# A change to a kernel

A Trainium2 kernel in Tile for eight cores. Each change is traced through the code before it is run; then its result is given, and at the end why.

## The inputs

From the reference program:

~~~python
kernel_name = 'mk_seq_preln_d1_jaxref_r8_29f8b2'
~~~

The reference program's inputs, by name, type and shape, before any split over the cores:

~~~text
L0_attn_x: bfloat16 [32, 256, 128]
L0_attn_in_proj_w: bfloat16 [512, 128]
L0_attn_conv_w: bfloat16 [256, 256, 4]
L0_attn_conv_b: bfloat16 [256]
L0_attn_dt_w: bfloat16 [256, 256]
L0_attn_dt_b: bfloat16 [256]
L0_attn_A_log: bfloat16 [256, 16]
L0_attn_D: bfloat16 [256]
L0_attn_B_w: bfloat16 [16, 256]
L0_attn_C_w: bfloat16 [16, 256]
L0_attn_out_w: bfloat16 [128, 256]
L0_ffn_sg_w: bfloat16 [256, 128]
L0_ffn_su_w: bfloat16 [256, 128]
L0_ffn_sd_w: bfloat16 [128, 256]
L0_ffn_router_w: bfloat16 [8, 128]
L0_ffn_routing_bias: bfloat16 [8]
L0_ffn_wg: bfloat16 [8, 256, 128]
L0_ffn_wu: bfloat16 [8, 256, 128]
L0_ffn_wd: bfloat16 [8, 128, 256]
~~~

## The kernel

This version passes the check below.

~~~python
import contextlib
import concourse.bass as bass
from concourse import mybir
from concourse.masks import make_identity
F32 = mybir.dt.float32
FR = mybir.dt.float32r
BF = mybir.dt.bfloat16
F16 = mybir.dt.float16
ALU = mybir.AluOpType
ACT = mybir.ActivationFunctionType
ENG = mybir.EngineType
PSUM = bass.MemoryType.PSUM
DRAM = bass.MemoryType.DRAM
GB = (1, 2, 1)
B0 = (0, 1, 3)
NG = len(GB)
S = 256
NS = 16
LOOK = 11
def input_shard_spec():
    return {"L0_attn_x": (("core_a", "core_b", "hbm"), None, None)}
def kernel(tc, ins, outs):
    nc = tc.nc
    out = outs[0]
    g_ = lambda n: ins["L0_attn_" + n]
    f_ = lambda n: ins["L0_ffn_" + n]
    x = g_("x")
    st = contextlib.ExitStack()
    with st:
        cp = st.enter_context(tc.tile_pool(name="const", bufs=1))
        wp = st.enter_context(tc.tile_pool(name="work", bufs=3))
        dp = st.enter_context(tc.tile_pool(name="dram", bufs=1, space=DRAM))
        psy = st.enter_context(tc.tile_pool(name="psy", bufs=2, space=PSUM))
        psb = st.enter_context(tc.tile_pool(name="psb", bufs=2, space=PSUM))
        psa = st.enter_context(tc.tile_pool(name="psa", bufs=1, space=PSUM))
        psm = st.enter_context(tc.tile_pool(name="psm", bufs=3, space=PSUM))
        def ps(name="pm", dt=F32, n=512):
            return psm.tile([128, n], dt, name=name, tag="pm")
        xs = [cp.tile([128, GB[g], 2, 128], BF, name=f"xs{g}") for g in range(NG)]
        def load_x(g):
            nc.sync.dma_start(out=xs[g][:].rearrange("k b p d -> k b (p d)"),
                              in_=x[B0[g]:B0[g] + GB[g]].rearrange("b (k p) d -> k b (p d)", p=2))
        cwb = wp.tile([128, 2, 2, 1024], BF, name="cwb", tag="wb", bufs=1)
        cw = cwb[:, 0]
        win = cp.tile([128, 4, 128], BF, name="win")
        dtw = cp.tile([128, 2, 256], BF, name="dtw")
        bcw = cp.tile([16, 2, 256], BF, name="bcw")
        alog = cp.tile([128, 2, NS], BF, name="alog")
        vec = cp.tile([128, 3, 2], BF, name="vec")
        outw = cp.tile([128, 256], BF, name="outw")
        rwn = cp.tile([8, 128], BF, name="rwn")
        rb = cp.tile([128, 8], BF, name="rb")
        wn = cp.tile([128, 3, 9, 256], BF, name="wn", tag="wn")
        cwsrc = g_("conv_w")[:, :, :].rearrange("(o p) i k -> p o (i k)", p=128)
        nc.scalar.dma_start(out=cwb[:, 0, 0], in_=cwsrc[:, 0])
        nc.sync.dma_start(out=cwb[:, 0, 1], in_=cwsrc[:, 1])
        nc.scalar.dma_start(out=win[:], in_=g_("in_proj_w")[:, :].rearrange("(o p) d -> p o d", p=128))
        load_x(0)
        nc.scalar.dma_start(out=dtw[:], in_=g_("dt_w")[:, :].rearrange("(o p) i -> p o i", p=128))
        nc.sync.dma_start(out=bcw[:, 0], in_=g_("B_w")[:, :])
        nc.sync.dma_start(out=bcw[:, 1], in_=g_("C_w")[:, :])
        with nc.allow_non_contiguous_dma(reason="small"):
            for i, n in enumerate(("conv_b", "dt_b", "D")):
                nc.gpsimd.dma_start(out=vec[:, i, :], in_=g_(n)[:].rearrange("(o p) -> p o", p=128))
        nc.sync.dma_start(out=alog[:], in_=g_("A_log")[:, :].rearrange("(o p) n -> p o n", p=128))
        def late_loads():
            for g in range(1, NG):
                load_x(g)
            nc.sync.dma_start(out=outw[:], in_=g_("out_w")[:, :])
            wgn = wn[:, 0].rearrange("p e (o h) -> p e o h", o=2)
            wun = wn[:, 1].rearrange("p e (o h) -> p e o h", o=2)
            wdn = wn[:, 2]
            nc.sync.dma_start(out=rwn[:], in_=f_("router_w")[:, :])
            nc.sync.dma_start(out=rb[:], in_=f_("routing_bias")[:].unsqueeze(0).to_broadcast([128, 8]))
            nc.sync.dma_start(out=wgn[:, 8], in_=f_("sg_w")[:, :].rearrange("(o p) h -> p o h", p=128))
            nc.sync.dma_start(out=wun[:, 8], in_=f_("su_w")[:, :].rearrange("(o p) h -> p o h", p=128))
            nc.sync.dma_start(out=wdn[:, 8], in_=f_("sd_w")[:, :])
            nc.sync.dma_start(out=wgn[:, 0:8], in_=f_("wg")[:, :, :].rearrange("e (o p) h -> p e o h", p=128))
            nc.sync.dma_start(out=wun[:, 0:8], in_=f_("wu")[:, :, :].rearrange("e (o p) h -> p e o h", p=128))
            nc.sync.dma_start(out=wdn[:, 0:8], in_=f_("wd")[:, :, :].rearrange("e h i -> h e i"))
        idf = cp.tile([128, 128], F32, name="idf")
        make_identity(nc, idf[:])
        idb = cp.tile([128, 128], BF, name="idb")
        idh = cp.tile([128, 128], F16, name="idh")
        idr = cp.tile([128, 128], FR, name="idr")
        nc.vector.tensor_copy(idb[:], idf[:])
        nc.vector.tensor_copy(idr[:], idf[:])
        nc.vector.tensor_copy(idh[:], idf[:])
        ones1 = cp.tile([128, 512], BF, name="ones1")
        nc.vector.memset(ones1[:], 1.0)
        eps1 = cp.tile([128, 128], BF, name="eps1")
        nc.vector.memset(eps1[:], 1e-6 / 128)
        nhalf = cp.tile([128, 4], F32, name="nhalf")
        nc.gpsimd.memset(nhalf[:], -0.5)
        xT = [cp.tile([128, GB[g], S + 4], FR, name=f"xT{g}") for g in range(NG)]
        for g in range(NG):
            nc.gpsimd.memset(xT[g][:].bitcast(F32), 0.0)
        vecf = cp.tile([128, 3, 2], F32, name="vecf")
        nc.vector.tensor_copy(vecf[:], vec[:])
        dtb2 = cp.tile([128, 2], F32, name="dtb2")
        nc.vector.tensor_scalar(out=dtb2[:], in0=vecf[:, 1], scalar1=0.5, scalar2=None, op0=ALU.mult)
        A = cp.tile([128, 2, NS], F32, name="A")
        nc.scalar.activation(A[:], alog[:], ACT.Exp)
        nc.vector.tensor_scalar(out=A[:], in0=A[:], scalar1=-1.0, scalar2=None, op0=ALU.mult)
        diagD = cp.tile([128, 2, 128], FR, name="diagD")
        cwT = cwb[:, 1].rearrange("p a (k o) -> p a k o", k=4)
        Wc = cp.tile([128, 4, 256], FR, name="Wc")
        dtwT = cp.tile([128, 2, 256], FR, name="dtwT")
        wzT = cp.tile([128, 256], FR, name="wzT")
        bT = cp.tile([128, 2, 16], FR, name="bT")
        cT = cp.tile([128, 2, 128], FR, name="cT")
        nc.gpsimd.memset(cT[:].bitcast(F32), 0.0)
        def prep_mamba():
            cwv = cw.rearrange("p o (i k) -> p o i k", k=4)
            for it in range(2):
                pt = ps("pt", BF, 1024)
                for o in range(2):
                    for k in range(4):
                        c = (k * 2 + o) * 128
                        nc.tensor.transpose(pt[:, c:c + 128], cwv[:, o, it * 128:(it + 1) * 128, k], idb[:])
                d = cwT[:, it].rearrange("p k o -> p (k o)")
                nc.scalar.copy(out=d[:, 0:512], in_=pt[:, 0:512])
                nc.vector.tensor_copy(d[:, 512:1024], pt[:, 512:1024])
            for kk in range(2):
                pc = ps()
                for k2 in range(2):
                    k = kk * 2 + k2
                    for it in range(2):
                        nc.tensor.matmul(pc[:, k2 * 256:(k2 + 1) * 256], lhsT=win[:, it, :], rhs=cwT[:, it, k, :],
                                         start=(it == 0), stop=(it == 1))
                d = Wc[:, kk * 2:kk * 2 + 2].rearrange("p k o -> p (k o)")
                if kk == 0:
                    nc.scalar.copy(out=d, in_=pc[:])
                else:
                    nc.vector.tensor_copy(d, pc[:])
        def prep_mamba2():
            pt = ps("pt", BF, 1024)
            for it in range(2):
                for o in range(2):
                    c = (it * 2 + o) * 128
                    nc.tensor.transpose(pt[:, c:c + 128], dtw[:, o, it * 128:(it + 1) * 128], idb[:])
            for it in range(2):
                for s in range(2):
                    c = 512 + (it * 2 + s) * 16
                    nc.tensor.transpose(pt[:, c:c + 16], bcw[:, s, it * 128:(it + 1) * 128], idb[0:16, 0:16])
            nc.vector.tensor_copy(dtwT[:].rearrange("p a b -> p (a b)"), pt[:, 0:512])
            bcv = pt[:, 512:576].rearrange("p (a s n) -> p a s n", a=2, s=2)
            nc.scalar.copy(out=bT[:], in_=bcv[:, :, 0, :])
            nc.scalar.copy(out=cT[:, :, 0:16], in_=bcv[:, :, 1, :])
        def prep_z():
            pt = ps("pt", BF, 1024)
            for o in range(2):
                nc.tensor.transpose(pt[:, o * 128:128 + o * 128], win[:, 2 + o, :], idb[:])
            nc.scalar.copy(out=wzT[:], in_=pt[:, 0:256])
            for o in range(2):
                nc.vector.tensor_scalar(out=diagD[:, o, :], in0=idf[:], scalar1=vecf[:, 2, o:o + 1], scalar2=None, op0=ALU.mult)
        wgT = cp.tile([128, 9, 256], BF, name="wgT")
        wuT = cp.tile([128, 9, 256], BF, name="wuT")
        wdT = cp.tile([128, 9, 2, 128], BF, name="wdT")
        outwT = cp.tile([128, 2, 128], FR, name="outwT")
        rwT = cp.tile([128, 8], F32, name="rwT")
        def prep_ffn():
            pt = ps("pt", BF, 1024)
            for it in range(2):
                nc.tensor.transpose(pt[:, it * 128:it * 128 + 128], outw[:, it * 128:it * 128 + 128], idb[:])
            nc.tensor.transpose(pt[:, 256:264], rwn[:], idb[0:8, 0:8])
            nc.scalar.mul(out=outwT[:].rearrange("p a b -> p (a b)"), in_=pt[:, 0:256], mul=0.5)
            nc.scalar.copy(out=rwT[:], in_=pt[:, 256:264])
            yield
            for w_, dst in enumerate((wgT, wuT, wdT)):
                s3 = wn[:, w_].rearrange("p e (o h) -> p (e o) h", o=2)
                d2 = dst[:].rearrange("p e i -> p (e i)") if dst is not wdT else dst[:].rearrange("p e o h -> p (e o h)")
                for c0 in range(0, 18, 6):
                    pt = ps("pt", BF, 1024)
                    for i in range(6):
                        nc.tensor.transpose(pt[:, i * 128:(i + 1) * 128], s3[:, c0 + i, :], idb[:])
                    nc.scalar.copy(out=d2[:, c0 * 128:(c0 + 6) * 128], in_=pt[:, 0:768])
                    yield
        TT = [GB[g] * S for g in range(NG)]
        u = [cp.tile([128, 2, TT[g]], FR, name=f"u{g}") for g in range(NG)]
        dt = [cp.tile([128, 2, TT[g]], F32, name=f"dt{g}") for g in range(NG)]
        sz = [cp.tile([128, 2, TT[g]], F32, name=f"sz{g}") for g in range(NG)]
        dtuT = [cp.tile([128, 2 * GB[g], 256], FR, name=f"dtuT{g}") for g in range(NG)]
        BT = [cp.tile([128, 2 * GB[g], 16], F32, name=f"BT{g}") for g in range(NG)]
        drow = [dp.tile([16, TT[g]], F16, name=f"drow{g}") for g in range(NG)]
        dw = [dp.tile([8, TT[g]], F16, name=f"dw{g}") for g in range(NG)]
        mine = [cp.tile([128, GB[g], 2, 128], BF, name=f"mine{g}") for g in range(NG)]
        Cb = [None] * NG
        ev_all = []
        CQ = 2
        def layernorm(g, src, dst, name):
            nt = 2 * GB[g]
            stt = wp.tile([128, nt, 6], F32, name=f"st{name}", tag="st")
            mv = wp.tile([128, nt, 2], F32, name=f"mv{name}", tag="mv")
            for i in range(nt):
                nc.vector.bn_stats(out=stt[:, i, :], in_=src(i))
            for i in range(nt):
                nc.vector.bn_aggr(out=mv[:, i, :], in_=stt[:, i, :])
            rs = wp.tile([128, nt], F32, name=f"rs{name}", tag="rs")
            nc.vector.tensor_scalar(out=rs[:], in0=mv[:, :, 1], scalar1=1e-5, scalar2=None, op0=ALU.add)
            nc.gpsimd.tensor_tensor(out=rs[:], in0=rs[:], in1=nhalf[:, 0:nt], op=ALU.pow)
            yield
            for i in range(nt):
                nc.vector.tensor_scalar(out=dst[:, i, :], in0=src(i), scalar1=mv[:, i, 0:1], scalar2=rs[:, i:i + 1],
                                        op0=ALU.subtract, op1=ALU.mult)
            yield
        def front_x(g):
            nb, nt = GB[g], 2 * GB[g]
            xl = wp.tile([128, nt, 128], FR, name=f"xl{g}", tag="xl", bufs=1)
            yield from layernorm(g, lambda i: xs[g][:, i // 2, i % 2, :], xl, f"a{g}")
            pt = ps()
            for i in range(nt):
                nc.tensor.matmul(pt[:, i * 128:(i + 1) * 128], lhsT=xl[:, i, :], rhs=idr[:], start=True, stop=True)
            ptv = pt[:, 0:nt * 128].rearrange("d (b p k) -> d b k p", b=nb, p=2)
            nc.scalar.copy(out=xT[g][:, :, 4:S + 4].rearrange("d b (k p) -> d b k p", p=2), in_=ptv)
            yield
        def load_c(g):
            q = len(Cb[g])
            if q < NS // CQ:
                t = wp.tile([128, CQ, TT[g]], F16, name=f"Cb{g}_{q}", tag="Cb", bufs=6)
                nc.sync.dma_start(out=t[:], in_=drow[g][CQ * q:CQ * q + CQ, :].unsqueeze(0).to_broadcast([128, CQ, TT[g]]))
                Cb[g].append(t)
        def front(g):
            nb, nt, T = GB[g], 2 * GB[g], TT[g]
            for o in range(2):
                pu = ps()
                for k in range(4):
                    nc.tensor.matmul(pu[:, 0:T], lhsT=Wc[:, k, o * 128:(o + 1) * 128],
                                     rhs=xT[g][:, :, 1 + k:1 + k + S], start=(k == 0), stop=(k == 3))
                nc.scalar.activation(u[g][:, o, :], pu[:, 0:T], ACT.Identity, bias=vecf[:, 0, o:o + 1])
            yield
            dth = wp.tile([128, 2, T], F32, name=f"dth{g}", tag="t4", bufs=2)
            for o in range(2):
                pd = ps()
                for it in range(2):
                    nc.tensor.matmul(pd[:, 0:T], lhsT=dtwT[:, it, o * 128:(o + 1) * 128], rhs=u[g][:, it, :], start=(it == 0), stop=(it == 1))
                nc.scalar.activation(dth[:, o, :], pd[:, 0:T], ACT.Tanh, scale=0.5, bias=dtb2[:, o:o + 1])
            yield
            pb = ps()
            for i in range(nt):
                for it in range(2):
                    nc.tensor.matmul(pb[:, i * 16:(i + 1) * 16], lhsT=u[g][:, it, i * 128:(i + 1) * 128], rhs=bT[:, it, :],
                                     start=(it == 0), stop=(it == 1))
            nc.scalar.copy(out=BT[g][:].rearrange("p a n -> p (a n)"), in_=pb[:, 0:nt * 16])
            pc = ps()
            for it in range(2):
                nc.tensor.matmul(pc[:, 0:T], lhsT=cT[:, it, :], rhs=u[g][:, it, :], start=(it == 0), stop=(it == 1))
            crow = wp.tile([16, T], F16, name=f"crow{g}", tag="th", bufs=2)
            nc.scalar.copy(out=crow[:], in_=pc[0:16, 0:T])
            nc.sync.dma_start(out=drow[g][:], in_=crow[:])
            Cb[g] = []
            for q in range(2):
                load_c(g)
            yield
            for o in range(2):
                nc.vector.tensor_scalar(out=dth[:, o], in0=dth[:, o], scalar1=0.5, scalar2=0.5, op0=ALU.mult, op1=ALU.add)
                nc.vector.tensor_scalar(out=dt[g][:, o], in0=dth[:, o], scalar1=1e-4, scalar2=1.0, op0=ALU.max, op1=ALU.min)
            dtu = wp.tile([128, 2, T], FR, name=f"dtu{g}", tag="t4", bufs=2)
            for o in range(2):
                nc.vector.tensor_tensor(out=dtu[:, o], in0=dt[g][:, o], in1=u[g][:, o].bitcast(F32), op=ALU.mult)
            for o in range(2):
                nc.vector.memset(dt[g][:, o].rearrange("p (b t) -> p b t", t=S)[:, :, 0:1], 1e30)
            yield
            for h in range(nb):
                pt = ps()
                for i2 in range(2):
                    for o in range(2):
                        c = (i2 * 2 + o) * 128
                        nc.tensor.matmul(pt[:, c:c + 128], lhsT=dtu[:, o, (2 * h + i2) * 128:(2 * h + i2 + 1) * 128], rhs=idr[:],
                                         start=True, stop=True)
                nc.scalar.copy(out=dtuT[g][:, 2 * h:2 * h + 2, :].rearrange("p a d -> p (a d)"), in_=pt[:])
            yield
        def zpath(g):
            T = TT[g]
            for o in range(2):
                pz = ps()
                nc.tensor.matmul(pz[:, 0:T], lhsT=wzT[:, o * 128:(o + 1) * 128], rhs=xT[g][:, :, 4:S + 4], start=True, stop=True)
                th = wp.tile([128, T], F32, name="th", tag="th", bufs=2)
                nc.scalar.activation(th[:], pz[:, 0:T], ACT.Tanh, scale=0.5)
                nc.vector.scalar_tensor_tensor(out=sz[g][:, o, :], in0=th[:], scalar=1.0, in1=pz[:, 0:T], op0=ALU.add, op1=ALU.mult)
            yield
        def units(g):
            return [(g, n, o) for n in range(NS) for o in ((None,) if GB[g] == 1 else (0, 1))]
        allu = [q for g in range(NG) for q in units(g)]
        atile = {}
        def exp_unit(i):
            g, n, o = allu[i]
            t = wp.tile([128, 512], F32, name="a", tag="a", bufs=LOOK + 3)
            if o is None:
                for o2 in range(2):
                    nc.scalar.activation(t[:, o2 * S:(o2 + 1) * S], dt[g][:, o2, :], ACT.Exp, scale=A[:, o2, n:n + 1])
            else:
                nc.scalar.activation(t[:], dt[g][:, o, :], ACT.Exp, scale=A[:, o, n:n + 1])
            atile[i] = t
        diag = {}
        Yt = {}
        def diag_unit(g, n):
            nt = 2 * GB[g]
            t = wp.tile([128, nt, 128], FR, name="diag", tag="diag", bufs=4)
            nc.gpsimd.affine_select(out=t[:], in_=BT[g][:, :, n].unsqueeze(2).to_broadcast([128, nt, 128]), pattern=[[0, nt], [-1, 128]],
                                    compare_op=ALU.is_equal, fill=0.0, base=0, channel_multiplier=1)
            diag[(g, n)] = t
        def start_y(g):
            if GB[g] == 1:
                t = psy.tile([128, 512], F32, name=f"Y{g}", tag="Y")
                Yt[(g, None)] = t
                for o in range(2):
                    nc.tensor.matmul(t[:, o * S:(o + 1) * S], lhsT=diagD[:, o, :], rhs=u[g][:, o, :], start=(o == 0), stop=False,
                                     skip_group_check=True)
            else:
                for o in range(2):
                    t = psy.tile([128, 512], F32, name=f"Y{g}_{o}", tag="Y")
                    Yt[(g, o)] = t
                    nc.tensor.matmul(t[:], lhsT=diagD[:, o, :], rhs=u[g][:, o, :], start=True, stop=False, skip_group_check=True)
        pbt, hct = {}, {}
        DV = lambda i: i % 5 == 4
        def prod_b(i):
            g, n, o = allu[i]
            if (g, n) not in diag:
                diag_unit(g, n)
            dg = diag[(g, n)]
            pb = psb.tile([128, 512], F32, name="pb", tag="pb")
            pbt[i] = pb
            nc.tensor.matmul(pb[:], lhsT=eps1[:], rhs=ones1[:], start=True, stop=False, skip_group_check=True)
            c = 0
            for o2 in ((0, 1) if o is None else (o,)):
                for j in range(2 * GB[g]):
                    nc.tensor.matmul(pb[:, c:c + 128], lhsT=dtuT[g][:, j, o2 * 128:(o2 + 1) * 128], rhs=dg[:, j, :],
                                     start=False, stop=(c == 384), skip_group_check=True)
                    c += 128
        def scan_unit(i):
            g, n, o = allu[i]
            while len(Cb[g]) < min(NS // CQ, n // CQ + 4):
                load_c(g)
            dv = DV(i)
            h = wp.tile([128, 512], F16 if dv else F32, name="h", tag="h")
            nc.vector.tensor_tensor_scan(out=h[:], data0=atile.pop(i)[:], data1=pbt.pop(i)[:], initial=0.0, op0=ALU.mult, op1=ALU.add)
            hC = wp.tile([128, 512], F16 if dv else FR, name="hC", tag="hC", bufs=4)
            cb = Cb[g][n // CQ][:, n % CQ, :]
            eng = nc.vector if dv else nc.gpsimd
            if o is None:
                eng.tensor_tensor(out=hC[:].rearrange("p (o t) -> p o t", o=2), in0=h[:].rearrange("p (o t) -> p o t", o=2),
                                  in1=cb.unsqueeze(1).to_broadcast([128, 2, S]), op=ALU.mult)
            else:
                eng.tensor_tensor(out=hC[:], in0=h[:], in1=cb, op=ALU.mult)
            hct[i] = hC
        def add_y(i):
            g, n, o = allu[i]
            nc.tensor.matmul(Yt[(g, o)][:], lhsT=idh[:] if DV(i) else idr[:], rhs=hct.pop(i)[:], start=False, stop=(n == NS - 1), skip_group_check=True)
        def post(g):
            nb, nt, T = GB[g], 2 * GB[g], TT[g]
            tail = g == NG - 1
            yz = wp.tile([128, 2, nb, 2, 128], FR, name=f"yz{g}", tag="t4", bufs=2)
            for o in range(2):
                src = Yt[(g, None)][:, o * S:(o + 1) * S] if nb == 1 else Yt[(g, o)][:]
                nc.vector.tensor_tensor(out=yz[:, o].rearrange("q b p k -> q b k p"), in0=src.rearrange("q (b k p) -> q b k p", b=nb, p=2),
                                        in1=sz[g][:, o, :].rearrange("q (b k p) -> q b k p", b=nb, p=2), op=ALU.mult)
            yield
            px = ps()
            for i in range(nt):
                for o in range(2):
                    nc.tensor.matmul(px[:, i * 128:(i + 1) * 128], lhsT=yz[:, o, i // 2, i % 2, :], rhs=outwT[:, o, :],
                                     start=(o == 0), stop=(o == 1))
            x1 = wp.tile([128, nt, 128], F32, name=f"x1_{g}", tag="x1", bufs=2)
            nc.vector.tensor_tensor(out=x1[:].rearrange("k i d -> k (i d)"), in0=px[:, 0:nt * 128],
                                    in1=xs[g][:].rearrange("k b p d -> k (b p d)"), op=ALU.add)
            xt = wp.tile([128, nt, 128], F32, name=f"xt{g}", tag="xt", bufs=1)
            yield
            yield from layernorm(g, lambda i: x1[:, i, :], xt, f"b{g}")
            pt = ps()
            for i in range(nt):
                nc.tensor.transpose(pt[:, i * 128:(i + 1) * 128], xt[:, i, :], idf[:])
            xtF = wp.tile([128, T], F32, name=f"xtF{g}", tag="xtF", bufs=1)
            nc.vector.tensor_copy(xtF[:], pt[:, 0:T])
            xtT = wp.tile([128, T], F16, name=f"xtT{g}", tag="xtT", bufs=2)
            nc.scalar.copy(out=xtT[:], in_=pt[:, 0:T])
            pr = ps()
            for i in range(nt):
                nc.tensor.matmul(pr[:, i * 8:(i + 1) * 8], lhsT=xtF[:, i * 128:(i + 1) * 128], rhs=rwT[:], start=True, stop=True)
            lg = wp.tile([128, nt, 8], F32, name=f"lg{g}", tag="lg")
            nc.vector.tensor_tensor(out=lg[:], in0=pr[:, 0:nt * 8].rearrange("p (a b) -> p a b", b=8), in1=rb[:].unsqueeze(1).to_broadcast([128, nt, 8]), op=ALU.add)
            pp = wp.tile([128, nt, 8], F32, name=f"pp{g}", tag="pp")
            nc.scalar.activation(pp[:], lg[:], ACT.Tanh, scale=0.5)
            yield
            nc.vector.tensor_scalar(out=pp[:], in0=pp[:], scalar1=0.5, scalar2=0.5, op0=ALU.mult, op1=ALU.add)
            m8 = wp.tile([128, nt, 8], F32, name=f"m8{g}", tag="m8")
            for i in range(nt):
                nc.vector.max(out=m8[:, i, :], in_=pp[:, i, :])
            ssum = wp.tile([128, nt], F32, name=f"ssum{g}", tag="ssum")
            nc.vector.tensor_tensor(out=ssum[:], in0=m8[:, :, 0], in1=m8[:, :, 1], op=ALU.add)
            nc.vector.memset(m8[:, :, 2:8], -1.0)
            rep = wp.tile([128, nt, 8], F32, name=f"rep{g}", tag="rep")
            for i in range(nt):
                nc.vector.match_replace(out=rep[:, i, :], in_to_replace=m8[:, i, :], in_values=pp[:, i, :], imm_value=0.0)
            rsum = wp.tile([128, nt], F32, name=f"rsum{g}", tag="rsum")
            nc.vector.reciprocal(rsum[:], ssum[:])
            nc.vector.tensor_tensor(out=pp[:], in0=pp[:], in1=rep[:], op=ALU.subtract)
            wv = wp.tile([128, nt, 8], F16, name=f"wv{g}", tag="wv")
            nc.vector.tensor_tensor(out=wv[:], in0=pp[:], in1=rsum[:].unsqueeze(2).to_broadcast([128, nt, 8]), op=ALU.mult)
            yield
            xw = {}
            if not tail:
                pw = ps("pw", F16, 1024)
                for i in range(nt):
                    nc.tensor.transpose(pw[0:8, i * 128:(i + 1) * 128], wv[:, i, :], idh[:])
                wrow = wp.tile([8, T], F16, name=f"wrow{g}", tag="wrow", bufs=1)
                nc.scalar.copy(out=wrow[:], in_=pw[0:8, 0:T])
                nc.sync.dma_start(out=dw[g][:], in_=wrow[:])
                wb = wp.tile([128, 8, T], F16, name=f"wb{g}", tag="wb", bufs=1)
                for q in range(2):
                    nc.sync.dma_start(out=wb[:, 4 * q:4 * q + 4, :], in_=dw[g][4 * q:4 * q + 4, :].unsqueeze(0).to_broadcast([128, 4, T]))
            def scale(e):
                t = wp.tile([128, T], F16, name=f"xw{g}", tag="xw")
                if tail:
                    pw = ps()
                    for i in range(nt):
                        nc.tensor.matmul(pw[:, i * 128:(i + 1) * 128], lhsT=wv[:, i, e:e + 1].to_broadcast([128, 128]), rhs=idh[:], start=True, stop=True)
                    nc.vector.tensor_tensor(out=t[:], in0=xtT[:], in1=pw[:, 0:T], op=ALU.mult)
                else:
                    nc.gpsimd.tensor_tensor(out=t[:], in0=xtT[:], in1=wb[:, e, :], op=ALU.mult)
                xw[e] = t
            acc = psa.tile([128, nt, 128], F32, name=f"acc{g}", tag="acc")
            order = [8] + list(range(8))
            fu = [(e, (0, 1)) for e in order] if nb == 1 else [(e, (it,)) for e in order for it in range(2)]
            pgu, hht, sgu = {}, {}, {}
            def up(q):
                e, its = fu[q]
                if e < 8 and e not in xw:
                    scale(e)
                pg = ps()
                pu = ps()
                rhs_u = xtT[:] if e == 8 else xw[e][:]
                for c, it in enumerate(its):
                    nc.tensor.matmul(pg[:, c * T:(c + 1) * T], lhsT=wgT[:, e, it * 128:(it + 1) * 128], rhs=xtT[:], start=True, stop=True)
                for c, it in enumerate(its):
                    nc.tensor.matmul(pu[:, c * T:(c + 1) * T], lhsT=wuT[:, e, it * 128:(it + 1) * 128], rhs=rhs_u, start=True, stop=True)
                sg = wp.tile([128, 512], F16, name="sg", tag="sg")
                nc.scalar.activation(sg[:], pg[:], ACT.Silu)
                if tail and q % 2 == 0:
                    sgu[q] = (sg, pu)
                else:
                    us = wp.tile([128, 512], F16, name="us", tag="us")
                    nc.scalar.copy(out=us[:], in_=pu[:])
                    sgu[q] = (sg, us)
            def mul(q):
                hh = wp.tile([128, 512], F16, name="hh", tag="hh")
                a_, b_ = sgu.pop(q)
                nc.vector.tensor_tensor(out=hh[:], in0=a_[:], in1=b_[:], op=ALU.mult)
                hht[q] = hh
            def down(q):
                e, its = fu[q]
                hh = hht.pop(q)
                for c, it in enumerate(its):
                    for i in range(nt):
                        nc.tensor.matmul(acc[:, i, :], lhsT=hh[:, c * T + i * 128:c * T + (i + 1) * 128], rhs=wdT[:, e, it, :],
                                         start=(q == 0 and c == 0 and i == 0), stop=(q == len(fu) - 1 and it == 1), skip_group_check=True)
            for q in range(len(fu) + 2):
                if q + 1 < len(fu) and fu[q + 1][0] < 8 and fu[q + 1][0] not in xw:
                    scale(fu[q + 1][0])
                if q < len(fu):
                    up(q)
                if 0 <= q - 1 < len(fu):
                    mul(q - 1)
                if q >= 2:
                    down(q - 2)
                yield
            nc.vector.tensor_tensor(out=mine[g][:].rearrange("k b p d -> k (b p) d"), in0=acc[:], in1=x1[:], op=ALU.add)
            if not ev_all:
                ev_all.append(cp.tile([128, 8 * 4 * 256], BF, name="every", tag="wn"))
            every = ev_all[0][:, 2048 * B0[g]:2048 * (B0[g] + nb)].rearrange("k (r b f) -> k r b f", r=8, b=nb)
            mv_ = mine[g][:].rearrange("k b p d -> k (b p d)")
            ev = every.rearrange("k r b f -> k r (b f)")
            with tc.collective(replica_groups=[list(range(8))], shared_outs=[ev], sems=1) as cc:
                (recv,) = cc.sems
                inc = cc.remote_dma_broadcast_einops(ev, mv_, remote_sem=recv, repeat="R p f -> S p R f")
                cc.wait_inc(recv, inc, acquire=[ev])
            ov = out[:, :, :].rearrange("(r b) (k p) d -> k r b (p d)", b=4, p=2)
            for b in range(nb):
                if tail:
                    for hf in range(2):
                        (nc.sync if hf else nc.scalar).dma_start(out=ov[:, 4 * hf:4 * hf + 4, B0[g] + b, :], in_=every[:, 4 * hf:4 * hf + 4, b, :])
                else:
                    nc.sync.dma_start(out=ov[:, :, B0[g] + b, :], in_=every[:, :, b, :])
            yield
        def drain(gen):
            for _ in gen:
                pass
        with tc.manual_schedule(engines={ENG.Activation, ENG.SP}):
            prep_mamba()
            drain(front_x(0))
            prep_mamba2()
            drain(front(0))
            prep_z()
            late_loads()
            issued = 0
            done_front = 1
            def background():
                drain(zpath(0))
                yield
                for g in range(1, NG):
                    yield from front_x(g)
                    yield from front(g)
                    yield ("front", g)
                    yield from zpath(g)
                    if g == 1:
                        yield from prep_ffn()
            bg = [background()]
            ready = [units(0).__len__()]
            lim = [len(units(0))]
            nxt = [0]
            def step_bg():
                while bg:
                    try:
                        r = next(bg[0])
                        if isinstance(r, tuple):
                            lim[0] += len(units(r[1]))
                        return True
                    except StopIteration:
                        bg.pop(0)
                return False
            def pump(upto):
                while nxt[0] < min(upto, lim[0]):
                    exp_unit(nxt[0])
                    nxt[0] += 1
            def ensure(k):
                while lim[0] <= k and step_bg():
                    pass
                pump(k + 1)
            NU = len(allu)
            i = 0
            pump(4)
            prod_b(0)
            prod_b(1)
            for g in range(NG):
                start_y(g)
                for k in range(len(units(g))):
                    pump(i + LOOK)
                    ensure(i)
                    scan_unit(i)
                    if i + 2 < NU:
                        ensure(i + 2)
                        prod_b(i + 2)
                    if i + 4 < NU and allu[i + 4][0] == g and allu[i + 4][:2] not in diag:
                        diag_unit(*allu[i + 4][:2])
                    if k >= 1:
                        add_y(i - 1)
                    i += 1
                    step_bg()
                add_y(i - 1)
                bg.append(post(g))
            while step_bg():
                pass
~~~

## The check

Each version is built for the chip and then run in the instruction-level simulator with its race detector on. The run must end, and the outputs must be finite and agree with the reference within bounds. A version can fail by a data race, a semaphore race, a deadlock, NaN or inf, wrong values, a read of memory that it has not written, or a refusal by the build. The simulator fills memory that was never written with NaN and refuses most reads of bytes that still belong to an earlier tile. Tile gives a tile its slot at its first write; tiles of one tag take their slots in the order in which the code first writes them, while other ready work may be reordered; a deadlock over slots is found when the kernel is built.

## Change 1, to the kernel above

~~~diff
--- before.py
+++ after.py
@@ -485,7 +485,7 @@
         def drain(gen):
             for _ in gen:
                 pass
-        with tc.manual_schedule(engines={ENG.Activation, ENG.SP}):
+        with tc.manual_schedule(engines={ENG.Activation, ENG.SP, ENG.DVE, ENG.Pool, ENG.PE}):
             prep_mamba()
             drain(front_x(0))
             prep_mamba2()
~~~

### Trace

1. The diff has one hunk. `engines={ENG.Activation, ENG.SP}` becomes `engines={ENG.Activation, ENG.SP, ENG.DVE, ENG.Pool, ENG.PE}`. No buffer, shape, index, tag or operand changes. The touched property is issue order: DVE, Pool and PE streams join those held to the order the code writes them. Tags such as `Y`, `pb`, `pm`, `a`, `h`, `hC`, `t4` and `Cb` are affected through slot waits. The definition of `manual_schedule` is not printed. Its name and its argument are read here as "no reordering on these engines".

2. Data dependences first: can pinned order alone make a cycle? The code writes every producer before its consumer, so true dependences always point backward. A cycle needs a slot wait pointing forward: a tile's first write placed before the last read of the tile whose slot it takes.

3. Tag `pb`, bufs=2: `prod_b(0)`, `prod_b(1)`, then `scan_unit(i)` before `prod_b(i + 2)`. At i=0 the third tile comes after the scan of the first, and at i=61 the last `prod_b(63)` follows scan 61. The wait points backward.

4. Tag `a`, bufs 14: `pump(i + LOOK)` writes up to unit i+10 before scan i, so 11 are live. This fits.

5. Tag `pm`, bufs=3, in the tail: is `pu` kept too long? In trip 1, `pu` of q=0 is held while `pw`, `pg`, `pu` are written, and then `mul(0)` reads it. `pw` is freed by the DVE multiply in `scale`, already earlier in code. Even if the new `pu` waited on `mul(0)`, that multiply needs nothing later from PE. No cycle.

6. Tag `Cb`, bufs 6: `n // CQ + 4` leaves four live, plus two loaded ahead by the next group's `front`. That is six, which fits.

7. Tag `Y`, bufs=2. `GB = (1, 2, 1)`: group 0 has one tile Y0, group 1 has Y1_0 and Y1_1. `start_y(1)` stands right after unit 15, before `scan_unit(16)`. Y0 holds one slot and Y1_0 takes the other. Y1_1's matmul needs Y0 released. Who reads Y0 last? `post(0)`, at `src = Yt[(g, None)]...`, by a DVE `tensor_tensor` into `yz`.

8. Where is that read in code order? `bg.append(post(g))` queues it behind `background()`, and `step_bg` only advances `bg[0]`. Background yields: zpath(0) 1; front_x(1) 3 (total 4); front(1) 5 (9); the tuple (10); zpath(1) (11); prep_ffn 1+9 (21); front_x(2) (24); front(2) (29); tuple (30); zpath(2) (31). One step runs per unit. Does `ensure` pull extra ones? `lim` becomes 48 at step 10 (i=9) and 64 at step 30 (i=29), before i+2 reaches 16 or 48, so no. Post(0)'s first step is the 32nd, at the end of unit 31.

9. Follow the pinned streams. PE: `prod_b(17)`, `add_y(14)`, `add_y(15)`, Y1_0, Y1_1 (waits for Y0), then `prod_b(18)`. DVE: scans 16 and 17 have their pb tiles; scan 18 needs `prod_b(18)`, which PE holds behind Y1_1. The `yz` read of Y0 is behind scan 31 on DVE. So PE waits for DVE's `yz`, DVE waits at scan 18 for PE. The loop closes.

10. Why could the earlier set finish? With DVE and PE free, `yz` could be moved ahead of later scans and `prod_b(18)` ahead of Y1_1. `yz` must follow dth2 and dtu2 in tag `t4`, but those come before it in code as well. Pinning both engines removes this escape. Is one enough of an escape from Pool or ACT? Neither reads Y0, so neither can free the slot.

11. Remaining places: PSUM totals 2+2+1+3 = 8 banks, unchanged; operands are unchanged; no read loses its writer. Stricter order adds no race or wrong value.

12. Weighing: the Y slot cycle is met on every schedule that honours code order on PE and DVE, and it concerns slots, so the build should find it. The one doubt is the unprinted meaning of `manual_schedule`. The forecast is a deadlock at Y1_1.

Verdict before the run: it deadlocks (chance of passing: 6 in 100).

### Result

The version deadlocked.

~~~text
concourse.bass_interp.DeadlockException: Deadlock detected!
Tile Y1_1_788 (needed by I-789, InstMatmult from kernel.py::314) is waiting for a slot of tag 'Y' of pool 'psy' (bufs=2); all of that tag's slots are held by Y0_365, Y1_0_786.
If the tiles on a line above must be live at the same time, raise bufs= for their tag or give some of them another tag.
Core 0, ins I-803, InstMatmult from kernel.py::324 deadlocked waiting for instruction I-789, InstMatmult from kernel.py::314 to start in instruction I-803
Core 0, ins I-804, InstMatmult from kernel.py::328 deadlocked waiting for instruction I-803, InstMatmult from kernel.py::324 to start in instruction I-804
Core 0, ins I-805, InstMatmult from kernel.py::328 deadlocked waiting for instruction I-804, InstMatmult from kernel.py::328 to start in instruction I-805
Core 0, ins I-805, InstMatmult from kernel.py::328 deadlocked waiting for instruction I-803, InstMatmult from kernel.py::324 to start in instruction I-805
Core 0, ins I-806, InstMatmult from kernel.py::328 deadlocked waiting for instruction I-805, InstMatmult from kernel.py::328 to start in instruction I-806
Core 0, ins I-807, InstMatmult from kernel.py::328 deadlocked waiting for instruction I-804, InstMatmult from kernels/tile_own_b
~~~

## Trying a fix

Steps 7 to 9 found it: I-789, the first write of Y1_1_788, finds both `Y` slots held by Y0_365 and Y1_0_786, and I-803 to I-807 queue behind it on PE. The printed message is cut. Y0's read can be made to precede `start_y(1)`; running each `post`'s first stage early supplies that.

~~~diff
--- before.py
+++ after.py
@@ -548,5 +548,7 @@
                     step_bg()
                 add_y(i - 1)
-                bg.append(post(g))
+                post_gen = post(g)
+                next(post_gen)
+                bg.append(post_gen)
             while step_bg():
                 pass
~~~

Each `yz` read now follows the group's last `add_y` and precedes the next `start_y`, so both Y slots free backward. `sz` is ready by then. In `t4`, yz0 holds one of two slots through front(2), while dth2 dies before dtu2 begins, so two suffice. Counts for `pm`, `Cb`, `hC` and `diag` still fit, and PSUM stays at 8 banks. The doubt is how pinned Pool order meets the collectives. Chance of passing: 86 in 100.

The patched version passed the check.

The run confirms that the build now orders all five pinned engines and that the values agree; the patched version was not run on a chip. The patch cures the fault and keeps the whole `engines=` change. It adds an order: on DVE `yz` now waits for `add_y(15)` before scan 16 may start, and yz0 stays in `t4` until unit 31. No run tested the early stages of `post(1)` and `post(2)` alone.

## Why change 1 failed

The rule comes from the code and the check's account of slots: a slot of `psy` is freed only after its tile's last read, so once PE and DVE keep code order, that read must not stand behind work that waits for the new tile. Before the change, PE and DVE were not pinned, so `yz` could move ahead of later scans and `prod_b(18)` ahead of Y1_1.

On a chip. The build stops while the instructions are being ordered, so no program exists and nothing reaches a chip.

The trace in hindsight. The forecast was right. Steps 7 to 9 decided it, and they hold. Recounting gives 1+3+5+1+1+10+3+5+1+1 = 31 background yields, so `yz` was the 32nd step, at unit 31, as stated. `lim` becomes 48 at i=9 and 64 at i=29, also as stated. Step 1 guessed the meaning of `manual_schedule`, and step 12 kept that doubt; the message settles it for PE. The place that step 12 forecast is the one the message gives. The patched version fits the same account: it leaves every engine pinned and only moves the reader to an earlier place in the code.

To carry over. When engines are newly held to code order, check for each tag whether the last reader of the tile losing its slot is written before the first write of the tile that takes it, counting generator steps where the reader is emitted from a queue. A reader written later is still safe if nothing that it waits for, by data, by slots or by its engine's order, waits in turn for that first write.
